# A change to a kernel

A Trainium2 kernel in Tile for eight cores. Each change is traced through the code before it is run; then its result is given, and at the end why.

## The inputs

From the reference program:

~~~python
kernel_name = 'mk_adaln_d1_jaxref_r8_dc4506'
_drawn_inputs = setup_float32
def setup_float32(seed: int=0):
    np.random.seed(seed)
    _w = jnp.asarray
    def _L0_attn_setup():
        import jax, jax.numpy as jnp
        import numpy as np
        HEADS = 16
        KV_HEADS = 4
        DIM_HEAD = 128
        DIM = 256
        ROPE_BASE = 10000.0
        def rotate_half(t):
            t1, t2 = jnp.split(t, 2, axis=-1)
            return jnp.concatenate((-t2, t1), axis=-1)
        def apply_rotary(t, cos, sin):
            return t * cos + rotate_half(t) * sin
        key = jax.random.key(0)
        ks = jax.random.split(key, 6)
        b, n = (4, 128)
        s = 1.0 / np.sqrt(DIM)
        x = jax.random.normal(ks[0], (b, n, DIM), dtype=jnp.float32)
        Wq = jax.random.normal(ks[1], (DIM, HEADS * DIM_HEAD), dtype=jnp.float32) * s
        Wk = jax.random.normal(ks[2], (DIM, KV_HEADS * DIM_HEAD), dtype=jnp.float32) * s
        Wv = jax.random.normal(ks[3], (DIM, KV_HEADS * DIM_HEAD), dtype=jnp.float32) * s
        Wo = jax.random.normal(ks[4], (HEADS * DIM_HEAD, DIM), dtype=jnp.float32) * s
        head_scale = 1.0 + 0.02 * jax.random.normal(ks[5], (1, HEADS, 1, 1), dtype=jnp.float32)
        return {'x': x, 'Wq': Wq, 'Wk': Wk, 'Wv': Wv, 'Wo': Wo, 'head_scale': head_scale}
    _L0_attn_in = _L0_attn_setup()
    def _L0_ffn_setup():
        import jax, jax.numpy as jnp
        import numpy as np
        TOP_K = 4
        key = jax.random.key(0)
        ks = jax.random.split(key, 5)
        H, I, E = (256, 96, 32)
        s = 0.02
        return {'hidden_states': jax.random.normal(ks[0], (1, 128, H), jnp.float32), 'router_w': jax.random.normal(ks[1], (E, H), jnp.float32) * s, 'gate_w': jax.random.normal(ks[2], (E, I, H), jnp.float32) * s, 'up_w': jax.random.normal(ks[3], (E, I, H), jnp.float32) * s, 'down_w': jax.random.normal(ks[4], (E, H, I), jnp.float32) * s}
    _L0_ffn_in = _L0_ffn_setup()
    _L0_c = _w((lambda *s: np.random.randn(*s).astype(np.float32) * 0.05)(4, 256))
    _L0_wmod = _w((lambda *s: np.random.randn(*s).astype(np.float32) * 0.05)(256, 6 * 256) * 256 ** (-0.5))
    _d = {'L0_attn_x': _L0_attn_in['x'], 'L0_attn_Wq': _L0_attn_in['Wq'], 'L0_attn_Wk': _L0_attn_in['Wk'], 'L0_attn_Wv': _L0_attn_in['Wv'], 'L0_attn_Wo': _L0_attn_in['Wo'], 'L0_attn_head_scale': _L0_attn_in['head_scale'], 'L0_ffn_router_w': _L0_ffn_in['router_w'], 'L0_ffn_gate_w': _L0_ffn_in['gate_w'], 'L0_ffn_up_w': _L0_ffn_in['up_w'], 'L0_ffn_down_w': _L0_ffn_in['down_w'], 'L0_c': _L0_c, 'L0_wmod': _L0_wmod}
    _x0 = _d['L0_attn_x']
    _d['L0_attn_x'] = jax.random.normal(jax.random.fold_in(jax.random.key(0), 1), (4, 1024, 256), dtype=_x0.dtype)
    del _x0
    return _d
def setup_float32(seed=0):
    import zlib
    import numpy as np
    out = dict(_drawn_inputs(seed))
    spreads = {}
    factors = {'L0_attn_head_scale': 8.0,
     'L0_ffn_router_w': 8.0,
     'L0_ffn_gate_w': 8.0,
     'L0_ffn_up_w': 8.0,
     'L0_ffn_down_w': 8.0}
    for name, (base, spread) in spreads.items():
        noise = np.random.default_rng([zlib.crc32(name.encode()), seed]).standard_normal(out[name].shape)
        drawn = base * np.exp(spread * noise) if base else spread * noise
        out[name] = jnp.asarray(drawn.astype(out[name].dtype))
    for name, factor in factors.items():
        out[name] = (out[name] * factor).astype(out[name].dtype)
    return out
def setup_inputs():
    return {k: jnp.asarray(v).astype(jnp.bfloat16) for k, v in setup_float32(0).items()}
~~~

## The kernel

This version passes the check below.

~~~python
import numpy as np
import ml_dtypes
import concourse.bass as bass
import concourse.tile as tile
from concourse import mybir
BF = mybir.dt.bfloat16
F32 = mybir.dt.float32
FH = mybir.dt.float16
ACTF = mybir.ActivationFunctionType
OP = mybir.AluOpType
GROUPS = [list(range(8))]
CORES = ("core_a", "core_b", "hbm")
def input_shard_spec():
    return {
        "L0_attn_x": (("core_a", "core_b"), None, None),
        "L0_c": (("core_a", "core_b"), None),
        "L0_ffn_gate_w": (CORES, None, None),
        "L0_ffn_up_w": (CORES, None, None),
        "L0_ffn_down_w": (CORES, None, None),
    }
def _consts():
    ident = np.eye(128, dtype=np.float32)
    k = np.arange(128)[:, None]
    q = np.arange(128)[None, :]
    tri = (k <= q).astype(np.float32)
    masks = np.stack([np.ones((128, 128), np.float32), tri, np.zeros((128, 128), np.float32)], axis=1)
    inv = 1.0 / 10000.0 ** (np.arange(0, 128, 2, dtype=np.float32) / 128.0)
    fr = np.arange(1024, dtype=np.float32)[None, :] * inv[:, None].astype(np.float32)
    cos = np.concatenate([np.cos(fr), np.cos(fr)], 0)
    sin = np.concatenate([np.sin(fr), -np.sin(fr)], 0)
    small = np.concatenate([ident, masks.reshape(128, 384)], 1)
    table = np.concatenate([ident, cos, sin], 1)
    return small.astype(ml_dtypes.bfloat16), table.astype(np.float16)
def kernel(tc, ins, outs):
    nc = tc.nc
    out = outs[0]
    x, c = ins["L0_attn_x"], ins["L0_c"]
    Wq, Wk, Wv, Wo = (ins["L0_attn_" + n] for n in ("Wq", "Wk", "Wv", "Wo"))
    hs, rw = ins["L0_attn_head_scale"], ins["L0_ffn_router_w"]
    gw, uw, dw, wmod = ins["L0_ffn_gate_w"], ins["L0_ffn_up_w"], ins["L0_ffn_down_w"], ins["L0_wmod"]
    V, S, P, T = nc.vector, nc.scalar, nc.gpsimd, nc.tensor
    small_np, table_np = _consts()
    small_d = nc.inline_tensor(small_np, name="small_consts")
    table_d = nc.inline_tensor(table_np, name="rope_table")
    half = V.partition_id() % 2
    from contextlib import ExitStack
    with ExitStack() as st:
        con = st.enter_context(tc.sbuf_pool(name="con", bufs=1))
        wk = st.enter_context(tc.sbuf_pool(name="wk", bufs=3))
        ps = st.enter_context(tc.psum_pool(name="ps", bufs=3))
        dr = st.enter_context(tc.tile_pool(name="dr", bufs=1, space=bass.MemoryType.DRAM))
        mhalf = con.tile([128, 8], F32, name="mhalf")
        P.memset(mhalf[:], -0.5)
        warm = con.tile([128, 1], F32, name="warm")
        P.memset(warm[:], 1.0)
        P.tensor_tensor(warm[:], warm[:], mhalf[:, 0:1], OP.pow)
        xs = con.tile([128, 8, 256], BF, name="xs")
        xv = x[0].rearrange("(t p) f -> p t f", p=128)
        nc.sync.dma_start(out=xs[:, 0:4], in_=xv[:, 0:4])
        cT = con.tile([128, 2], BF, name="cT")
        nc.scalar.dma_start(out=cT[:], in_=c[0].rearrange("(k p) -> p k", p=128), allow_slow_non_contiguous=True)
        nc.sync.dma_start(out=xs[:, 4:8], in_=xv[:, 4:8])
        setup = con.tile([128, 6144], BF, name="setup", tag="D")
        wm = setup[:, 0:3072].rearrange("p (k n) -> p k n", k=2)
        wmv = wmod[:, :].rearrange("(k p) n -> p k n", p=128)
        nc.scalar.dma_start(out=wm[:, :, 0:512], in_=wmv[:, :, 0:512])
        tab0 = con.tile([128, 2176], FH, name="tab0")
        ident = tab0[:, 0:128]
        tab = tab0[:, 128:2176].rearrange("p (a n) -> p a n", a=2)
        nc.sync.dma_start(out=tab0[:, 0:128], in_=table_d[:, 0:128])
        wks = con.tile([128, 2, 512], BF, name="wks")
        nc.sync.dma_start(out=wks[:], in_=Wk[:, :].rearrange("(k p) n -> p k n", p=128))
        wqs = con.tile([128, 2, 2048], BF, name="wqs", tag="A")
        wqv = Wq[:, :].rearrange("(k p) n -> p k n", p=128)
        nc.scalar.dma_start(out=wqs[:, :, 0:512], in_=wqv[:, :, 0:512])
        nc.sync.dma_start(out=tab0[:, 128:2176], in_=table_d[:, 128:2176])
        wvs = con.tile([128, 2, 512], BF, name="wvs")
        nc.scalar.dma_start(out=wvs[:], in_=Wv[:, :].rearrange("(k p) n -> p k n", p=128))
        sm = con.tile([128, 512], BF, name="sm")
        identb = sm[:, 0:128]
        nc.sync.dma_start(out=sm[:], in_=small_d[:, :])
        nc.sync.dma_start(out=wqs[:, :, 512:1024], in_=wqv[:, :, 512:1024])
        nc.sync.dma_start(out=wm[:, :, 512:1536], in_=wmv[:, :, 512:1536])
        gn = setup[:, 3072:3840].rearrange("p (t h) -> p t h", t=3)
        nc.sync.dma_start(out=gn, in_=gw[:, :, :].rearrange("e i h -> (e i) h").rearrange("(t p) h -> p t h", p=128))
        un = setup[:, 3840:4608].rearrange("p (t h) -> p t h", t=3)
        nc.sync.dma_start(out=un, in_=uw[:, :, :].rearrange("e i h -> (e i) h").rearrange("(t p) h -> p t h", p=128))
        dn = setup[:, 4608:5376].rearrange("p (k e i) -> p k e i", k=2, e=4)
        for k in range(2):
            nc.sync.dma_start(out=dn[:, k], in_=dw[:, k * 128:(k + 1) * 128, :].rearrange("e p i -> p e i"))
        nc.sync.dma_start(out=wqs[:, :, 1024:2048], in_=wqv[:, :, 1024:2048])
        wos = con.tile([128, 16, 256], BF, name="wos")
        nc.sync.dma_start(out=wos[:], in_=Wo[:, :].rearrange("(h p) n -> p h n", p=128))
        hsb = con.tile([128, 16], BF, name="hsb")
        nc.sync.dma_start(out=hsb[:], in_=hs[0].rearrange("h a b -> (a b) h").broadcast_to([128, 16]))
        rn = con.tile([32, 256], BF, name="rn")
        nc.sync.dma_start(out=rn[:], in_=rw[:, :])
        def ptile(shape, dt, tag):
            return ps.tile(shape, dt, tag=tag, name=tag, bufs={"s": 3, "po": 2, "m": 2, "y": 1}[tag])
        mv = con.tile([128, 8, 2], F32, name="mv")
        rstd = con.tile([128, 8], F32, name="rstd")
        ve = con.tile([128, 8], F32, name="ve")
        xn = con.tile([128, 8, 256], FH, name="xn", tag="E")
        def emit_ln(t0):
            for t in range(t0, t0 + 4):
                s6 = wk.tile([128, 6], F32, name="s6", bufs=4)
                V.bn_stats(s6[:], xs[:, t])
                V.bn_aggr(mv[:, t], s6[:])
            sl = slice(t0, t0 + 4)
            V.tensor_scalar(ve[:, sl], mv[:, sl, 1], 1e-5, None, OP.add)
            P.tensor_tensor(rstd[:, sl], ve[:, sl], mhalf[:, sl], OP.pow)
        def emit_xn(t0):
            for t in range(t0, t0 + 4):
                V.tensor_scalar(xn[:, t], xs[:, t], mv[:, t, 0:1], rstd[:, t:t + 1], OP.subtract, OP.mult)
        emit_ln(0)
        cf = con.tile([128, 2], F32, name="cf")
        S.activation(cf[:], cT[:], ACTF.Tanh, scale=0.5)
        sc0 = con.tile([128, 2], F32, name="sc0")
        V.scalar_tensor_tensor(sc0[:], cf[:], 1.0, cT[:], OP.add, OP.mult)
        scb = con.tile([128, 2], BF, name="scb")
        V.tensor_scalar(scb[:], sc0[:], 0.5, None, OP.mult)
        mods = con.tile([128, 4, 2], F32, name="mods")
        c1a = con.tile([128, 2, 2], F32, name="c1a")
        def emit_mod(a0):
            pm = ptile([128, 4], F32, "m")
            for a in range(2):
                off = (0, 256, 768, 1024)[a0 + a]
                for m in range(2):
                    for k in range(2):
                        T.matmul(pm[:, a * 2 + m:a * 2 + m + 1], wm[:, k, off + m * 128:off + (m + 1) * 128], scb[:, k:k + 1], start=(k == 0), stop=(k == 1))
            V.tensor_copy(mods[:, a0:a0 + 2].rearrange("p a b -> p (a b)"), pm[:])
            V.tensor_scalar(c1a[:, a0 // 2], mods[:, a0 + 1], 1.0, None, OP.add)
        gates = con.tile([128, 2, 256], F32, name="gates")
        def emit_gates():
            scB = con.tile([128, 2, 128], BF, name="scB")
            V.tensor_copy(scB[:], scb[:].unsqueeze(2).broadcast_to([128, 2, 128]))
            for a, off in enumerate((512, 1280)):
                pg = ptile([128, 256], F32, "m")
                for k in range(2):
                    T.matmul(pg[:], scB[:, k], wm[:, k, off:off + 256], start=(k == 0), stop=(k == 1))
                sg = wk.tile([128, 256], F32, name="sg", tag="f32t")
                V.tensor_scalar(sg[:], pg[:], 0.0, 2.0, OP.is_ge, OP.mult)
                mg = wk.tile([128, 256], F32, name="mg", tag="f32t")
                V.tensor_scalar(sg[:], sg[:], -1.0, None, OP.add)
                V.tensor_tensor(mg[:], pg[:], sg[:], OP.mult)
                V.scalar_tensor_tensor(gates[:, a], mg[:], 0.25, sg[:], OP.max, OP.mult)
        hT = con.tile([128, 2, 1024], FH, name="hT")
        def emit_hT(hf):
            for k in range(2):
                pt = ptile([128, 4, 128], FH, "m")
                for i in range(4):
                    T.transpose(pt[:, i], xn[:, hf * 4 + i, k * 128:(k + 1) * 128], ident)
                S.activation(hT[:, k, hf * 512:(hf + 1) * 512], pt[:].rearrange("p a b -> p (a b)"), ACTF.Identity, bias=mods[:, 0, k:k + 1], scale=c1a[:, 0, k:k + 1])
        emit_mod(0)
        emit_xn(0)
        emit_ln(4)
        emit_hT(0)
        emit_xn(4)
        emit_hT(1)
        hq = con.tile([128, 2, 512], FH, name="hq")
        for k in range(2):
            V.tensor_copy(hq[:, k].rearrange("p (j q) -> p j q", j=4), hT[:, k].rearrange("p (j h q) -> p j h q", j=4, h=2)[:, :, bass.ds(half, 1), :].rearrange("p j h q -> p j (h q)"))
        tabq = con.tile([128, 2, 512], FH, name="tabq")
        for k in range(2):
            V.tensor_copy(tabq[:, k].rearrange("p (j q) -> p j q", j=4), tab[:, k].rearrange("p (j h q) -> p j h q", j=4, h=2)[:, :, bass.ds(half, 1), :].rearrange("p j h q -> p j (h q)"))
        msk = con.tile([128, 2, 128], BF, name="msk")
        V.tensor_copy(msk[:], sm[:, 128:512].rearrange("p (a q) -> p a q", a=3)[:, bass.ds(1 - half, 2), :])
        xq = con.tile([128, 4, 256], BF, name="xq")
        V.tensor_copy(xq[:], xs[:].rearrange("p (j h) f -> p j h f", h=2)[:, :, bass.ds(half, 1), :].rearrange("p j h f -> p j (h f)"))
        V1 = con.tile([128, 8, 4, 129], BF, name="V1", tag="B")
        P.memset(V1[:, :, :, 128:129], 1.0)
        def emit_v(t):
            pv = ptile([128, 512], F32, "m")
            for k in range(2):
                T.matmul(pv[:], hT[:, k, t * 128:(t + 1) * 128], wvs[:, k], start=(k == 0), stop=(k == 1))
            S.copy(V1[:, t, :, 0:128], pv[:].rearrange("p (g d) -> p g d", g=4))
        def rope(dst, src_ps, cos, sin):
            qb = wk.tile([128, 512], FH, name="qb")
            S.copy(qb[:], src_ps[:])
            t1 = wk.tile([128, 512], FH, name="t1")
            t2 = wk.tile([128, 512], FH, name="t2")
            P.tensor_tensor(t1[:], qb[:], cos, OP.mult)
            V.tensor_tensor(t2[0:64], qb[64:128], sin[64:128], OP.mult)
            V.tensor_tensor(t2[64:128], qb[0:64], sin[0:64], OP.mult)
            V.tensor_tensor(dst, t1[:].rearrange("p (j q) -> p j q", j=4), t2[:].rearrange("p (j q) -> p j q", j=4), OP.add)
        kT = con.tile([128, 4, 1024], FH, name="kT")
        qTs = {}
        def emit_k(g, hf):
            pk = ptile([128, 512], F32, "m")
            for k in range(2):
                T.matmul(pk[:], wks[:, k, g * 128:(g + 1) * 128], hT[:, k, hf * 512:(hf + 1) * 512], start=(k == 0), stop=(k == 1))
            rope(kT[:, g, hf * 512:(hf + 1) * 512].rearrange("p (j q) -> p j q", j=4), pk, tab[:, 0, hf * 512:(hf + 1) * 512], tab[:, 1, hf * 512:(hf + 1) * 512])
        def emit_q(g, r, wq=None):
            h = g * 4 + r if wq is None else r
            src = wqs if wq is None else wq
            if r == 0:
                qTs[g] = con.tile([128, 4, 4, 128], FH, name="qT", bufs=2)
            pq = ptile([128, 512], F32, "m")
            for k in range(2):
                T.matmul(pq[:], src[:, k, h * 128:(h + 1) * 128], hq[:, k], start=(k == 0), stop=(k == 1))
            rope(qTs[g][:, :, r, :], pq, tabq[:, 0], tabq[:, 1])
        wloc = con.tile([128, 2304], BF, name="wloc", tag="F")
        WF = con.tile([128, 8, 2304], BF, name="WF")
        def emit_wprep():
            for a, src in enumerate((gn, un)):
                for k in range(2):
                    pt = ptile([128, 384], BF, "m")
                    for m in range(3):
                        T.transpose(pt[:, m * 128:(m + 1) * 128], src[:, m, k * 128:(k + 1) * 128], identb)
                    V.tensor_copy(wloc[:, a * 768 + k * 384:a * 768 + (k + 1) * 384], pt[:])
            for k in range(2):
                pt = ptile([128, 384], BF, "m")
                dv = dn[:, k].rearrange("p e i -> p (e i)")
                for m in range(3):
                    T.transpose(pt[:, m * 128:(m + 1) * 128], dv[:, m * 128:(m + 1) * 128], identb)
                V.tensor_copy(wloc[:, 1536:2304].rearrange("p (m n) -> p m n", m=3)[:, :, k * 128:(k + 1) * 128], pt[:].rearrange("p (m n) -> p m n", m=3))
            with tc.collective(replica_groups=GROUPS, shared_outs=[WF[:]], sems=1) as cc:
                (recv,) = cc.sems
                inc = cc.remote_dma_broadcast_einops(WF[:], wloc[:], remote_sem=recv, repeat="R p f -> S p R f")
                cc.wait_inc(recv, inc, acquire=[WF[:]])
        rT = con.tile([128, 2, 32], BF, name="rT")
        def emit_misc():
            pt = ptile([128, 2, 32], BF, "m")
            for k in range(2):
                T.transpose(pt[:, k], rn[:, k * 128:(k + 1) * 128], identb[0:32, 0:32])
            V.tensor_copy(rT[:], pt[:])
            P.tensor_tensor(wos[:], wos[:], hsb[:].unsqueeze(2).broadcast_to([128, 16, 256]), OP.mult)
        oT = con.tile([128, 4, 16, 128], FH, name="oT", tag="C")
        SCALE = float(1.0 / np.sqrt(128.0))
        rlb = con.tile([128, 64], F32, name="rlb")
        def emit_s(j, g):
            n = 2 * (j + 1)
            pT = wk.tile([128, 8, 512], BF, name="pT", bufs=2)
            for kt in range(n):
                s = ptile([128, 512], F32, "s")
                T.matmul(s[:], kT[:, g, kt * 128:(kt + 1) * 128], qTs[g][:, j].rearrange("p r q -> p (r q)"), start=True, stop=True)
                S.activation(pT[:, kt], s[:], ACTF.Exp, scale=SCALE)
            pm_ = pT[:, n - 2:n].rearrange("p a (r q) -> p a r q", r=4)
            (P if j >= 2 else V).tensor_tensor(pm_, pm_, msk[:].unsqueeze(2).broadcast_to([128, 2, 4, 128]), OP.mult)
            return pT
        def emit_pv(j, g, pT):
            n = 2 * (j + 1)
            on = wk.tile([128, 512], FH, name="on")
            for pr in range(2):
                po = ptile([128, 2, 129], F32, "po")
                for r in range(2):
                    rr = pr * 2 + r
                    for kt in range(n):
                        T.matmul(po[:, r], pT[:, kt, rr * 128:(rr + 1) * 128], V1[:, kt, g], start=(kt == 0), stop=(kt == n - 1))
                c0 = (j * 16) + g * 4 + pr * 2
                rl = rlb[:, c0:c0 + 2].unsqueeze(2)
                V.reciprocal(rl, po[:, :, 128:129])
                V.tensor_tensor(on[:, pr * 256:(pr + 1) * 256].rearrange("p (r d) -> p r d", r=2), po[:, :, 0:128], rl.broadcast_to([128, 2, 128]), OP.mult)
            pt = ptile([128, 4, 128], FH, "m")
            for r in range(4):
                T.transpose(pt[:, r], on[:, r * 128:(r + 1) * 128], ident)
            S.copy(oT[:, j, g * 4:(g + 1) * 4, :], pt[:])
        x1 = con.tile([128, 4, 256], F32, name="x1")
        h2T = con.tile([128, 2, 4, 128], FH, name="h2T")
        wT = con.tile([32, 2, 256], BF, name="wT")
        def emit_post(j):
            pw = ptile([128, 256], F32, "m")
            for h in range(16):
                T.matmul(pw[:], oT[:, j, h], wos[:, h], start=(h == 0), stop=(h == 15))
            ta = wk.tile([128, 256], F32, name="ta", tag="f32t")
            V.tensor_tensor(ta[:], pw[:], gates[:, 0], OP.mult)
            V.tensor_tensor(x1[:, j], ta[:], xq[:, j], OP.add)
            s6 = wk.tile([128, 6], F32, name="s6b")
            V.bn_stats(s6[:], x1[:, j])
            m2 = wk.tile([128, 2], F32, name="m2")
            V.bn_aggr(m2[:], s6[:])
            ve2 = wk.tile([128, 1], F32, name="ve2")
            V.tensor_scalar(ve2[:], m2[:, 1:2], 1e-5, None, OP.add)
            rs2 = wk.tile([128, 1], F32, name="rs2")
            P.tensor_tensor(rs2[:], ve2[:], mhalf[:, 0:1], OP.pow)
            xn2 = wk.tile([128, 256], FH, name="xn2")
            V.tensor_scalar(xn2[:], x1[:, j], m2[:, 0:1], rs2[:], OP.subtract, OP.mult)
            for k in range(2):
                pt = ptile([128, 128], FH, "m")
                T.transpose(pt[:], xn2[:, k * 128:(k + 1) * 128], ident)
                S.activation(h2T[:, k, j], pt[:], ACTF.Identity, bias=mods[:, 2, k:k + 1], scale=c1a[:, 1, k:k + 1])
            pr = ptile([128, 32], F32, "m")
            for k in range(2):
                T.matmul(pr[:], h2T[:, k, j], rT[:, k], start=(k == 0), stop=(k == 1))
            lg = wk.tile([128, 32], F32, name="lg")
            V.tensor_copy(lg[:], pr[:])
            t8 = wk.tile([128, 8], F32, name="t8")
            V.max(t8[:], lg[:])
            nm = wk.tile([128, 1], F32, name="nm")
            V.tensor_scalar(nm[:], t8[:, 0:1], -1.0, None, OP.mult)
            V.memset(t8[:, 4:8], -3.0e38)
            rep = wk.tile([128, 32], F32, name="rep")
            V.match_replace(rep[:], t8[:], lg[:], 3.0e38)
            ex = wk.tile([128, 32], F32, name="ex")
            S.activation(ex[:], lg[:], ACTF.Exp, bias=nm[:])
            V.tensor_tensor(rep[:], rep[:], lg[:], OP.not_equal)
            em = wk.tile([128, 32], F32, name="em")
            sm4 = wk.tile([128, 1], F32, name="sm4")
            V.scalar_tensor_tensor(em[:], ex[:], 0.5, rep[:], OP.mult, OP.mult, accum_out=sm4[:])
            rsm = wk.tile([128, 1], F32, name="rsm")
            V.reciprocal(rsm[:], sm4[:])
            wtok = wk.tile([128, 32], BF, name="wtok")
            V.tensor_scalar(wtok[:], em[:], rsm[:], 0.5, OP.mult, OP.mult)
            pt = ptile([32, 128], BF, "m")
            T.transpose(pt[:], wtok[:], identb)
            V.tensor_copy(wT[:, j // 2, (j % 2) * 128:(j % 2 + 1) * 128], pt[:])
        wBs = {}
        def emit_wb(pair, fresh=True):
            if fresh:
                wBs[pair] = con.tile([128, 24, 256], BF, name=f"wB{pair}", tag="DA"[pair])
            wB = wBs[pair]
            wd = dr.tile([32, 256], BF, name=f"wd{pair}")
            nc.sync.dma_start(out=wd[:], in_=wT[:, pair])
            wv = wB[:].rearrange("p (a m) n -> p a m n", m=3)
            sv = wd[:].rearrange("(a e) n -> e a n", e=4)
            pieces = [(0, 0, 96, 0), (0, 96, 32, 1), (1, 0, 64, 1), (1, 64, 64, 2), (2, 0, 32, 2), (2, 32, 96, 3)]
            for i, (m, p0, np_, e) in enumerate(pieces):
                src = sv[e:e + 1].broadcast_to([np_, 8, 256])
                nc.sync.dma_start(out=wv[p0:p0 + np_, :, m, :], in_=src)
        hfirst = con.tile([128, 2, 256], BF, name="hfirst")
        obs = [con.tile([128, 2, 256], BF, name=f"ob{p}") for p in range(2)]
        NI = 12
        def emit_gu(pair, i):
            G = ptile([128, 2, 256], F32, "s")
            U = ptile([128, 2, 256], F32, "po")
            for dst, base in ((G, 0), (U, 768)):
                for z in range(2):
                    r, m = divmod(2 * i + z, 3)
                    for k in range(2):
                        o = base + k * 384 + m * 128
                        T.matmul(dst[:, z], WF[:, r, o:o + 128], h2T[:, k, 2 * pair:2 * pair + 2].rearrange("p j q -> p (j q)"), start=(k == 0), stop=(k == 1))
            th = wk.tile([128, 2, 256], BF, name="th")
            S.activation(th[:], G[:], ACTF.Tanh, scale=0.5)
            av = wk.tile([128, 2, 256], BF, name="av")
            V.scalar_tensor_tensor(av[:], th[:], 1.0, G[:], OP.add, OP.mult)
            uv = wk.tile([128, 2, 256], BF, name="uv")
            V.tensor_tensor(uv[:], U[:], av[:], OP.mult)
            hv = hfirst if (pair, i) == (1, 0) else wk.tile([128, 2, 256], BF, name="hv")
            P.tensor_tensor(hv[:], uv[:], wBs[pair][:, 2 * i:2 * i + 2], OP.mult)
            return hv
        def emit_down(y, i, hv):
            for z in range(2):
                r, m = divmod(2 * i + z, 3)
                for tt in range(2):
                    T.matmul(y[:, tt], hv[:, z, tt * 128:(tt + 1) * 128], WF[:, r, 1536 + m * 256:1536 + (m + 1) * 256], start=(i == 0 and z == 0 and tt == 0), stop=(i == NI - 1 and z == 1), skip_group_check=True)
        def emit_ffn(pair, first=None):
            y = ptile([128, 2, 256], F32, "y")
            for i in range(NI):
                emit_down(y, i, first if first is not None and i == 0 else emit_gu(pair, i))
            ob = obs[pair]
            for tt in range(2):
                ty = wk.tile([128, 256], F32, name="ty", tag="f32t")
                V.tensor_tensor(ty[:], y[:, tt], gates[:, 1], OP.mult)
                V.tensor_tensor(ob[:, tt], ty[:], x1[:, 2 * pair + tt], OP.add)
        def emit_send(pair):
            ob = obs[pair]
            ev = con.tile([128, 8, 512], BF, name=f"ev{pair}", tag="BC"[pair])
            with tc.collective(replica_groups=GROUPS, shared_outs=[ev[:]], sems=1) as cc:
                (recv,) = cc.sems
                inc = cc.remote_dma_broadcast_einops(ev[:], ob[:].rearrange("p a b -> p (a b)"), remote_sem=recv, repeat="R p f -> S p R f")
                cc.wait_inc(recv, inc, acquire=[ev[:]])
            ov = out[:, :, :].rearrange("b (w j h p) f -> w b p h j f", w=2, j=2, h=2, p=128)
            evv = ev[:].rearrange("p (b h) (j f) -> b p h j f", h=2, j=2)
            for b in range(4):
                for h in range(2):
                    (nc.sync if h == 0 else nc.scalar).dma_start(out=ov[pair, b][:, h], in_=evv[b][:, h])
        def emit_check():
            ok = wk.tile([128, 64], F32, name="ok")
            cnt = wk.tile([128, 1], F32, name="cnt")
            V.tensor_scalar(ok[:], rlb[:], 1e20, None, OP.is_lt)
            V.scalar_tensor_tensor(ok[:], rlb[:], 1e-25, ok[:], OP.is_gt, OP.mult, accum_out=cnt[:])
            ones = wk.tile([128, 1], F32, name="ones")
            V.memset(ones[:], 1.0)
            pc = ptile([1, 1], F32, "m")
            T.matmul(pc[:], cnt[:], ones[:], start=True, stop=True)
            flag = con.tile([1, 1], mybir.dt.int32, name="flag")
            V.tensor_scalar(flag[:], pc[:], -1.0, 8192.0, OP.mult, OP.add)
            return nc.values_load(flag[0:1, 0:1], min_val=0, max_val=8192)
        def emit_exact():
            mq = wk.tile([128, 2, 128], F32, name="mq", bufs=1)
            for a in range(2):
                pt = ptile([128, 128], BF, "m")
                T.transpose(pt[:], msk[:, a], identb)
                V.tensor_scalar(mq[:, a], pt[:], -1.0, 1e30, OP.add, OP.mult)
            ss = con.tile([128, 1024], F32, name="ss", tag="E")
            scratch = con.tile([128, 2304], BF, name="scratch", tag="F")
            wqg = scratch[:, 0:1024].rearrange("p (k n) -> p k n", k=2)
            pq = scratch[:, 1024:2048]
            for g in range(4):
                nc.sync.dma_start(out=wqg, in_=wqv[:, :, g * 512:(g + 1) * 512])
                for r in range(4):
                    emit_q(g, r, wqg)
                for j in range(4):
                    n = 2 * (j + 1)
                    pT = wk.tile([128, 8, 512], BF, name="pT", bufs=2)
                    for r in range(4):
                        for c0 in range(0, n, 4):
                            w = min(4, n - c0) * 128
                            s_ = ptile([128, 512], F32, "s")
                            T.matmul(s_[:, 0:w], qTs[g][:, j, r], kT[:, g, c0 * 128:c0 * 128 + w], start=True, stop=True)
                            V.tensor_copy(ss[:, c0 * 128:c0 * 128 + w], s_[:, 0:w])
                        mt = ss[:, (n - 2) * 128:n * 128]
                        V.tensor_tensor(mt, mt, mq[:].rearrange("p a q -> p (a q)"), OP.add)
                        nm = wk.tile([128, 1], F32, name="nmx")
                        V.tensor_reduce(nm[:], ss[:, 0:n * 128], mybir.AxisListType.X, OP.max)
                        V.tensor_scalar(nm[:], nm[:], -SCALE, None, OP.mult)
                        S.activation(pq[:, 0:n * 128], ss[:, 0:n * 128], ACTF.Exp, bias=nm[:], scale=SCALE)
                        for c0 in range(0, n, 4):
                            w = min(4, n - c0)
                            pt = ptile([128, 4, 128], BF, "m")
                            for i in range(w):
                                T.transpose(pt[:, i], pq[:, (c0 + i) * 128:(c0 + i + 1) * 128], identb)
                            V.tensor_copy(pT[:, c0:c0 + w, r * 128:(r + 1) * 128], pt[:, 0:w])
                    emit_pv(j, g, pT)
            for j in range(4):
                emit_post(j)
            emit_wb(0, fresh=False)
            emit_ffn(0)
            emit_wb(1, fresh=False)
            emit_gu(1, 0)
        emit_k(0, 0)
        emit_q(0, 0)
        emit_k(0, 1)
        for r in range(1, 4):
            emit_q(0, r)
        for t in range(8):
            emit_v(t)
        prev = None
        for g in range(4):
            for j in range(4):
                pT = emit_s(j, g)
                if g == 0:
                    (emit_wprep, emit_gates, lambda: emit_mod(2), emit_misc)[j]()
                if g < 3:
                    if j < 2:
                        emit_k(g + 1, j)
                    emit_q(g + 1, j)
                if prev is not None:
                    emit_pv(*prev)
                    if prev[1] == 3:
                        emit_post(prev[0])
                prev = (j, g, pT)
        emit_pv(*prev)
        emit_post(3)
        emit_wb(0)
        emit_wb(1)
        bad = emit_check()
        emit_ffn(0)
        emit_gu(1, 0)
        with tc.If(bad != 0, preferred_fallthrough_block=False):
            emit_exact()
        emit_send(0)
        emit_ffn(1, hfirst)
        emit_send(1)
~~~

## The check

Each version is built for the chip and then run in the instruction-level simulator with its race detector on. The run must end, and the outputs must be finite and agree with the reference within bounds. A version can fail by a data race, a semaphore race, a deadlock, NaN or inf, wrong values, a read of memory that it has not written, or a refusal by the build. The simulator fills memory that was never written with NaN and refuses most reads of bytes that still belong to an earlier tile. Tile gives a tile its slot at its first write; tiles of one tag take their slots in the order in which the code first writes them, while other ready work may be reordered; a deadlock over slots is found when the kernel is built. The race detector takes semaphore waits and drains, with what follows from them, as order. Queue order serves between TensorE's matmuls and transposes, except in the row-tile case below; on another engine it does not order a compute instruction's write after an earlier compute instruction's read, whatever the distance. It also counts as data races, when nothing orders them, two engines on one PSUM bank and 32-partition quadrant, reads included; two matmuls from different row tiles of one tiling mode into one bank and quadrant; and two Pool instructions in which different Q7 cores both read or both write the same 16 partitions, the cores being counted from each operand's start partition. A wait on an engine's compute instruction covers its earlier compute instructions. Most reads of SBUF or PSUM bytes last written under another tensor's name are refused, padding included.

## Change 1, to the kernel above

~~~diff
--- before.py
+++ after.py
@@ -184,21 +184,18 @@
             V.tensor_tensor(t2[64:128], qb[0:64], sin[0:64], OP.mult)
             V.tensor_tensor(dst, t1[:].rearrange("p (j q) -> p j q", j=4), t2[:].rearrange("p (j q) -> p j q", j=4), OP.add)
         kT = con.tile([128, 4, 1024], FH, name="kT")
-        qTs = {}
+        qT = con.tile([128, 4, 4, 4, 128], FH, name="qT", tag="C")
         def emit_k(g, hf):
             pk = ptile([128, 512], F32, "m")
             for k in range(2):
                 T.matmul(pk[:], wks[:, k, g * 128:(g + 1) * 128], hT[:, k, hf * 512:(hf + 1) * 512], start=(k == 0), stop=(k == 1))
             rope(kT[:, g, hf * 512:(hf + 1) * 512].rearrange("p (j q) -> p j q", j=4), pk, tab[:, 0, hf * 512:(hf + 1) * 512], tab[:, 1, hf * 512:(hf + 1) * 512])
-        def emit_q(g, r, wq=None):
-            h = g * 4 + r if wq is None else r
-            src = wqs if wq is None else wq
-            if r == 0:
-                qTs[g] = con.tile([128, 4, 4, 128], FH, name="qT", bufs=2)
+        def emit_q(g, r):
+            h = g * 4 + r
             pq = ptile([128, 512], F32, "m")
             for k in range(2):
-                T.matmul(pq[:], src[:, k, h * 128:(h + 1) * 128], hq[:, k], start=(k == 0), stop=(k == 1))
-            rope(qTs[g][:, :, r, :], pq, tabq[:, 0], tabq[:, 1])
+                T.matmul(pq[:], wqs[:, k, h * 128:(h + 1) * 128], hq[:, k], start=(k == 0), stop=(k == 1))
+            rope(qT[:, g, :, r, :], pq, tabq[:, 0], tabq[:, 1])
         wloc = con.tile([128, 2304], BF, name="wloc", tag="F")
         WF = con.tile([128, 8, 2304], BF, name="WF")
         def emit_wprep():
@@ -225,21 +222,24 @@
                 T.transpose(pt[:, k], rn[:, k * 128:(k + 1) * 128], identb[0:32, 0:32])
             V.tensor_copy(rT[:], pt[:])
             P.tensor_tensor(wos[:], wos[:], hsb[:].unsqueeze(2).broadcast_to([128, 16, 256]), OP.mult)
-        oT = con.tile([128, 4, 16, 128], FH, name="oT", tag="C")
+        oTs = {}
         SCALE = float(1.0 / np.sqrt(128.0))
         rlb = con.tile([128, 64], F32, name="rlb")
         def emit_s(j, g):
             n = 2 * (j + 1)
             pT = wk.tile([128, 8, 512], BF, name="pT", bufs=2)
-            for kt in range(n):
+            for kt in [n - 2, n - 1] + list(range(n - 2)):
                 s = ptile([128, 512], F32, "s")
-                T.matmul(s[:], kT[:, g, kt * 128:(kt + 1) * 128], qTs[g][:, j].rearrange("p r q -> p (r q)"), start=True, stop=True)
+                T.matmul(s[:], kT[:, g, kt * 128:(kt + 1) * 128], qT[:, g, j].rearrange("p r q -> p (r q)"), start=True, stop=True)
                 S.activation(pT[:, kt], s[:], ACTF.Exp, scale=SCALE)
-            pm_ = pT[:, n - 2:n].rearrange("p a (r q) -> p a r q", r=4)
-            (P if j >= 2 else V).tensor_tensor(pm_, pm_, msk[:].unsqueeze(2).broadcast_to([128, 2, 4, 128]), OP.mult)
+                if kt == n - 1:
+                    pm_ = pT[:, n - 2:n].rearrange("p a (r q) -> p a r q", r=4)
+                    (P if j >= 2 else V).tensor_tensor(pm_, pm_, msk[:].unsqueeze(2).broadcast_to([128, 2, 4, 128]), OP.mult)
             return pT
         def emit_pv(j, g, pT):
             n = 2 * (j + 1)
+            if g == 0:
+                oTs[j] = con.tile([128, 16, 128], FH, name="oT", bufs=2)
             on = wk.tile([128, 512], FH, name="on")
             for pr in range(2):
                 po = ptile([128, 2, 129], F32, "po")
@@ -254,14 +254,14 @@
             pt = ptile([128, 4, 128], FH, "m")
             for r in range(4):
                 T.transpose(pt[:, r], on[:, r * 128:(r + 1) * 128], ident)
-            S.copy(oT[:, j, g * 4:(g + 1) * 4, :], pt[:])
+            S.copy(oTs[j][:, g * 4:(g + 1) * 4, :], pt[:])
         x1 = con.tile([128, 4, 256], F32, name="x1")
         h2T = con.tile([128, 2, 4, 128], FH, name="h2T")
         wT = con.tile([32, 2, 256], BF, name="wT")
         def emit_post(j):
             pw = ptile([128, 256], F32, "m")
             for h in range(16):
-                T.matmul(pw[:], oT[:, j, h], wos[:, h], start=(h == 0), stop=(h == 15))
+                T.matmul(pw[:], oTs[j][:, h], wos[:, h], start=(h == 0), stop=(h == 15))
             ta = wk.tile([128, 256], F32, name="ta", tag="f32t")
             V.tensor_tensor(ta[:], pw[:], gates[:, 0], OP.mult)
             V.tensor_tensor(x1[:, j], ta[:], xq[:, j], OP.add)
@@ -317,7 +317,8 @@
             for i, (m, p0, np_, e) in enumerate(pieces):
                 src = sv[e:e + 1].broadcast_to([np_, 8, 256])
                 nc.sync.dma_start(out=wv[p0:p0 + np_, :, m, :], in_=src)
-        hfirst = con.tile([128, 2, 256], BF, name="hfirst")
+        NPRE = 2
+        hpre = [con.tile([128, 2, 256], BF, name=f"hpre{i}") for i in range(NPRE)]
         obs = [con.tile([128, 2, 256], BF, name=f"ob{p}") for p in range(2)]
         NI = 12
         def emit_gu(pair, i):
@@ -335,7 +336,7 @@
             V.scalar_tensor_tensor(av[:], th[:], 1.0, G[:], OP.add, OP.mult)
             uv = wk.tile([128, 2, 256], BF, name="uv")
             V.tensor_tensor(uv[:], U[:], av[:], OP.mult)
-            hv = hfirst if (pair, i) == (1, 0) else wk.tile([128, 2, 256], BF, name="hv")
+            hv = hpre[i] if pair == 1 and i < NPRE else wk.tile([128, 2, 256], BF, name="hv")
             P.tensor_tensor(hv[:], uv[:], wBs[pair][:, 2 * i:2 * i + 2], OP.mult)
             return hv
         def emit_down(y, i, hv):
@@ -343,10 +344,15 @@
                 r, m = divmod(2 * i + z, 3)
                 for tt in range(2):
                     T.matmul(y[:, tt], hv[:, z, tt * 128:(tt + 1) * 128], WF[:, r, 1536 + m * 256:1536 + (m + 1) * 256], start=(i == 0 and z == 0 and tt == 0), stop=(i == NI - 1 and z == 1), skip_group_check=True)
-        def emit_ffn(pair, first=None):
+        def emit_ffn(pair, skip=0, lag=1, between=lambda i: None):
             y = ptile([128, 2, 256], F32, "y")
-            for i in range(NI):
-                emit_down(y, i, first if first is not None and i == 0 else emit_gu(pair, i))
+            hvs = list(hpre[:skip])
+            for i in range(NI + lag):
+                if skip <= i < NI:
+                    hvs.append(emit_gu(pair, i))
+                if i >= lag:
+                    emit_down(y, i - lag, hvs[i - lag])
+                between(i)
             ob = obs[pair]
             for tt in range(2):
                 ty = wk.tile([128, 256], F32, name="ty", tag="f32t")
@@ -383,21 +389,16 @@
                 T.transpose(pt[:], msk[:, a], identb)
                 V.tensor_scalar(mq[:, a], pt[:], -1.0, 1e30, OP.add, OP.mult)
             ss = con.tile([128, 1024], F32, name="ss", tag="E")
-            scratch = con.tile([128, 2304], BF, name="scratch", tag="F")
-            wqg = scratch[:, 0:1024].rearrange("p (k n) -> p k n", k=2)
-            pq = scratch[:, 1024:2048]
-            for g in range(4):
-                nc.sync.dma_start(out=wqg, in_=wqv[:, :, g * 512:(g + 1) * 512])
-                for r in range(4):
-                    emit_q(g, r, wqg)
-                for j in range(4):
-                    n = 2 * (j + 1)
+            pq = con.tile([128, 1024], BF, name="pq", tag="F")
+            for j in range(4):
+                n = 2 * (j + 1)
+                for g in range(4):
                     pT = wk.tile([128, 8, 512], BF, name="pT", bufs=2)
                     for r in range(4):
                         for c0 in range(0, n, 4):
                             w = min(4, n - c0) * 128
                             s_ = ptile([128, 512], F32, "s")
-                            T.matmul(s_[:, 0:w], qTs[g][:, j, r], kT[:, g, c0 * 128:c0 * 128 + w], start=True, stop=True)
+                            T.matmul(s_[:, 0:w], qT[:, g, j, r], kT[:, g, c0 * 128:c0 * 128 + w], start=True, stop=True)
                             V.tensor_copy(ss[:, c0 * 128:c0 * 128 + w], s_[:, 0:w])
                         mt = ss[:, (n - 2) * 128:n * 128]
                         V.tensor_tensor(mt, mt, mq[:].rearrange("p a q -> p (a q)"), OP.add)
@@ -412,43 +413,57 @@
                                 T.transpose(pt[:, i], pq[:, (c0 + i) * 128:(c0 + i + 1) * 128], identb)
                             V.tensor_copy(pT[:, c0:c0 + w, r * 128:(r + 1) * 128], pt[:, 0:w])
                     emit_pv(j, g, pT)
-            for j in range(4):
                 emit_post(j)
             emit_wb(0, fresh=False)
             emit_ffn(0)
             emit_wb(1, fresh=False)
-            emit_gu(1, 0)
+            for i in range(NPRE):
+                emit_gu(1, i)
         emit_k(0, 0)
         emit_q(0, 0)
         emit_k(0, 1)
         for r in range(1, 4):
             emit_q(0, r)
-        for t in range(8):
+        for t in range(4):
             emit_v(t)
-        prev = None
+        pend = []
+        def flush():
+            for a in pend:
+                emit_pv(*a)
+                if a[1] == 3:
+                    emit_post(a[0])
+            pend.clear()
+        def att(j, g):
+            pT = emit_s(j, g)
+            flush()
+            pend.append((j, g, pT))
+        extra = {0: emit_wprep, 1: emit_gates, 2: lambda: emit_mod(2), 3: emit_misc}
         for g in range(4):
-            for j in range(4):
-                pT = emit_s(j, g)
-                if g == 0:
-                    (emit_wprep, emit_gates, lambda: emit_mod(2), emit_misc)[j]()
-                if g < 3:
-                    if j < 2:
-                        emit_k(g + 1, j)
-                    emit_q(g + 1, j)
-                if prev is not None:
-                    emit_pv(*prev)
-                    if prev[1] == 3:
-                        emit_post(prev[0])
-                prev = (j, g, pT)
-        emit_pv(*prev)
-        emit_post(3)
+            if g:
+                emit_k(g, 0)
+                for r in range(4):
+                    emit_q(g, r)
+                emit_k(g, 1)
+            att(0, g)
+            extra[g]()
+            att(1, g)
+            if g == 0:
+                for t in range(4, 8):
+                    emit_v(t)
+        att(2, 0)
         emit_wb(0)
+        for g in range(1, 4):
+            att(2, g)
+        for g in range(4):
+            att(3, g)
+        flush()
+        bad = emit_check()
         emit_wb(1)
-        bad = emit_check()
         emit_ffn(0)
-        emit_gu(1, 0)
+        for i in range(NPRE):
+            emit_gu(1, i)
         with tc.If(bad != 0, preferred_fallthrough_block=False):
             emit_exact()
         emit_send(0)
-        emit_ffn(1, hfirst)
+        emit_ffn(1, NPRE)
         emit_send(1)
~~~

### Trace

1. The hunks, in order.
 - `qT` becomes one `con` tile of 4·4·4·128·2 = 16384 B under tag "C". `emit_q` loses its `wq` argument.
 - `oT` becomes `oTs[j]`, 4096 B each, tag "oT", bufs=2.
 - `emit_s` visits `[n - 2, n - 1] + list(range(n - 2))` and masks inside the loop.
 - `emit_pv` allocates at `g == 0`, and its copy and `emit_post` index `oTs[j]`.
 - `hfirst` becomes `hpre[0..1]`, with `emit_gu` choosing among them.
 - `emit_ffn` takes `skip`, `lag` and `between`.
 - `emit_exact` drops the reload of Wq, puts `j` outermost, and gives `pq` tag "F".
 - The main schedule is rewritten: `pend`, `flush`, `att`, `extra`, an early `emit_wb(0)`, `emit_check` before `emit_wb(1)`, and two early `emit_gu(1, i)`.

2. Names and shapes. `qTs`, `scratch`, `wqg` and `hfirst` have no remaining use. `qT[:, g, :, r, :]` is [128, 4, 128], the shape of `t1` viewed as `p (j q) -> p j q`. `qT[:, g, j]` is [128, 4, 128] and flattens to 512 contiguous columns. `qT[:, g, j, r]` is the [128, 128] stationary operand of the exact path. `rope` and its engines are unchanged, so no operand changes memory.

3. Does every `qT` and `kT` region exist before its read? For g=0, `emit_k(0, 0)`, `emit_q(0, 0)`, `emit_k(0, 1)` and three more q calls precede `att(0, 0)`. For g=1..3, `if g:` emits k half 0, four q, k half 1, then `att(0, g)`. `att(2, 0)` follows the whole loop, when all sixteen heads are written. The exact path reads the same persistent `qT`, so dropping the recomputation loses no producer.

4. `V1`. Four `emit_v` precede attention: `att(0, 0)` needs tiles 0..1 and `att(1, 0)` needs 0..3. Tiles 4..7 come after `att(1, 0)`, and the first read of them is `emit_pv(2, 0, pT)` in the flush of `att(2, 1)`. The ones column comes from the untouched `P.memset(V1[:, :, :, 128:129], 1.0)`.

5. Mask order in `emit_s`. At j=0, n=2 the list is [0, 1] and the mask runs after kt=1. At j=1 it is [2, 3, 0, 1], with the mask after kt=3. At j=3 it is [6, 7, 0..5], with the mask after kt=7. In each case both masked columns are already exponentials. Later Exp writes hit other columns of `pT` while Pool or VectorE works on n-2..n-1, so the bytes are disjoint. `emit_pv` reads only kt < n, after the mask by data dependence.

6. `pT` has two slots. `att` writes the new one, then `flush()` consumes the previous one, then appends. At most two are alive, so the third's first write waits on a pv already earlier in the code. `for a in pend` does not change the list while iterating, and `clear` follows.

7. The `oT` slots, two of them. `oTs[0]` is first written by pv(0,0) in `att(1, 0)`, and `oTs[1]` by pv(1,0) in `att(0, 1)`. pv(0,3) and `emit_post(0)` run in the flush of `att(1, 3)`; pv(1,3) and post(1) in that of `att(2, 0)`. `oTs[2]` is first written in `att(2, 1)`, after post(0) has read slot 0. `oTs[3]` is first written in `att(3, 1)`, after post(1). Post(2) comes in `att(3, 0)` and post(3) in the last flush. Could a third be needed while two are open? No: two j are open at once only in the first loop. In `emit_exact` the outer `j` closes each tile by `emit_post(j)` before the next.

8. Are post's other inputs ready? `extra[1]` makes gates, `extra[2]` makes `mods[:, 2:4]` and `c1a[:, 1]`, and `extra[3]` makes `rT` and scales `wos`. `extra[3]` stands between `att(0, 3)` and `att(1, 3)`, and the first post is in the flush of `att(1, 3)`. All four precede it.

9. The early `emit_wb(0)`. It reads `wT[:, 0]`, whose halves are written by post(0) and post(1); post(1) sits in the flush of `att(2, 0)`, just before. Its `wB0` takes tag "D" from `setup`. The last readers of `setup` are wprep (g=0), gates (g=1) and mod (g=2), all earlier. `wB1` takes tag "A" from `wqs`, last read by `emit_q(3, 3)`; the exact path no longer wants it. Posts 2 and 3 write `wT[:, 1]`, disjoint from the bytes the DMA reads. The six `pieces` still cover every partition for each m.

10. Tag "C" now holds `qT`, then `ev1`. The last read of `qT` is the exact matmul inside the `If`, before `emit_send(1)`. A peer's broadcast could arrive early unless a ready signal follows the slot's release; how the builder places that signal is not printed. The collective call itself is unaltered, and its slot is still one whose last reader is inside the same `If`. Tag "B" is likewise `V1`, then `ev0`.

11. Tag "F": `pq` (2048 B) follows `wloc` (4608 B). Exp writes `pq[:, 0:n * 128]`, and the transposes read w tiles from c0 on, ending exactly at n. No stale byte is read. `ss` is written to the same width before its max.

12. `emit_ffn(0)`, skip 0, lag 1. i=0 makes hv0; i=1 makes hv1 and runs down(0); i=12 runs down(11). Two hv are alive with three slots. `emit_ffn(1, NPRE)` binds skip=2: i=0 does nothing, i=1 runs down(0, hpre[0]), i=2 appends gu(1,2) at index 2 and runs down(1, hpre[1]), i=12 uses index 11. Each chunk is used once. `start` still falls on the first matmul into the bank of `y`. The Trainium skill says such a start clears bits over the whole 2 KiB bank, so the other half's first write overwrites; lag does not change the order of the downs.

13. `hpre` is written before the `If`, after `emit_wb(1)`, and rewritten inside it after the second `emit_wb(1, fresh=False)`. Both writes go to the same tile, so the read in `emit_ffn(1, NPRE)` follows whichever branch ran. `emit_check` reads all 64 columns of `rlb`, index `j*16 + g*4 + pr*2`, complete after the last flush.

14. Space. C stays 16384; two `oT` slots (8192) replace two q slots (8192); `hpre` adds 1024.
 - con: 12288 (D) + 12288 (A) + 36864 (WF) + 16384 (C) + 8256 (B) + 8192·3 (kT, wos, oT) + 4608 (F) + 4096·4 (xs, E, hT, x1) + 4352 (tab0) + 2048·10 (wks, wvs, gates, hq, tabq, xq, h2T, hpre, both obs as one) plus wT, sm, scB, msk, rn and small tiles, about 158,700 in all.
 - wk: pT 16384, rope 9216, FFN temporaries 12288, f32t and `on` 3072 each, the rest about 5,400, so about 49,500.
 The listed con sum has nine tiles of 2048, not ten: wks, wvs, gates, hq, tabq, xq, h2T, hpre, obs; the total of 158,700 counts nine. With rounding to 32 B the whole is about 209,200, against the 208 KiB (212,992 B) usable that the Trainium skill's SBUF page gives. About 3.8 KB remain. PSUM is 3+2+2+1 = 8 banks, unchanged.

15. Weighing. No fault was found on a certain or possible schedule. The riskiest new access is the write of `oTs[2]` into the slot of `oTs[0]`, closed by `emit_post(a[0])` in the flush of `att(1, 3)`, before `att(2, 1)`. What stays open is small: the thin SBUF margin and the unprinted collective handshake for `ev1`. The forecast is that the version passes.

Verdict before the run: it passes the check (chance of passing: 87 in 100).

### Result

The version passed the check.

## Why change 1 passed

A near version deadlocked:

~~~text
concourse.bass_interp.DeadlockException: Deadlock detected!
Tile oT_2268 (needed by I-2305, InstTensorCopy from kernel.py::257) is waiting for a slot of tag 'oT' (without tag= or offset=, a tile's tag is its name) of pool 'con' (bufs=2); all of that tag's slots are held by oT_2074, oT_2153.
Tile m_2454 (needed by I-2455, InstMatmult from kernel.py::413) is waiting for a slot of tag 'm' (without tag= or offset=, a tile's tag is its name) of pool 'ps' (bufs=2); all of that tag's slots are held by m_2300, m_2439.
[cut]
~~~

From that version to this one:

~~~diff
--- before.py
+++ after.py
@@ -391,7 +391,7 @@
             ss = con.tile([128, 1024], F32, name="ss", tag="E")
             pq = con.tile([128, 1024], BF, name="pq", tag="F")
-            for g in range(4):
-                for j in range(4):
-                    n = 2 * (j + 1)
+            for j in range(4):
+                n = 2 * (j + 1)
+                for g in range(4):
                     pT = wk.tile([128, 8, 512], BF, name="pT", bufs=2)
                     for r in range(4):
@@ -414,5 +414,4 @@
                             V.tensor_copy(pT[:, c0:c0 + w, r * 128:(r + 1) * 128], pt[:, 0:w])
                     emit_pv(j, g, pT)
-            for j in range(4):
                 emit_post(j)
             emit_wb(0, fresh=False)
~~~

The change cuts the attention output from one tile holding all four `j` to `oTs[j]`, taken by `con.tile([128, 16, 128], FH, name="oT", bufs=2)` at `g == 0`. A slot comes free only after `emit_post(j)` has read all sixteen heads. The rule, from the message and Tile's slot rule, is that a third tile of a two-slot tag deadlocks the build when the last readers of both earlier ones can come only after its first write.

The riskiest place is `emit_exact`. There `for j in range(4):` now encloses `for g in range(4):`, and `emit_post(j)` closes each trip, so one tile is open at a time. In the main path `emit_post(0)` and `emit_post(1)` run in the flushes of `att(1, 3)` and `att(2, 0)`, before `oTs[2]` is first written in the flush of `att(2, 1)`.

The near version had `g` outside and all posts after the loops. At g = 0, j = 2 it needed a third tile: `oT_2268`, needed by `I-2305`, waited while `oT_2074` and `oT_2153` held both slots. Those are likely j = 0 and j = 1, whose posts could come only after every `g`. The two hunks swap the loops and move the post inside. The build found the cycle, so no program existed.

On a chip. No chip run of this version is shown, and a pass in the simulator leaves that open.

The trace in hindsight. Step 7 decided it: it counted open `oT` tiles in both the main path and `emit_exact`, the place where the near version locked.

Step 14 holds in its totals. "2048·10" is a slip that the step itself corrects to nine tiles. Its 158,700 and 49,500, with "the rest about 5,400", are sums before padding: 158,672 B, 49,472 B and 5,440 B. Rounding each tile to 32 B adds 976 B, which accounts for "about 209,200". Recounted with padding, con is 158,848 B, wk 50,272 B and the whole 209,120 B, leaving about 3,700 B.

Step 10 leaves open how the builder places the collective's ready signal. The pass settles that doubt for the simulator only, and settles that the space fits the build.

To carry over. When one large tile is split into per-index tiles sharing fewer slots, check in every path, a fallback arm included, that the loop order reaches each tile's last reader before one tile more than the slots is first written.
